# A change to a kernel

A Trainium2 kernel in raw Bass. Each change is traced through the code before it is run; then its result is given, and at the end why.

## The inputs

From the reference program:

~~~python
kernel_name = 'mk_decoder_postln_d1_seqx_r8_88abc5'
~~~

The reference program's inputs, by name, type and shape:

~~~text
x: float32 [4, 256, 256]
ctx_2048: float32 [4, 256, 256]
L0_attn_w_qkv: float32 [768, 256]
L0_attn_w_o: float32 [256, 256]
L0_xattn_Wh: float32 [2, 128, 128]
L0_xattn_wg_w: float32 [256, 256]
L0_xattn_wo_w: float32 [256, 256]
L0_xattn_gn_gamma: float32 [256]
L0_xattn_gn_beta: float32 [256]
L0_ffn_A: float32 [64, 16, 256]
L0_ffn_B: float32 [64, 256, 16]
L0_ffn_W: float32 [256, 256]
L0_ffn_bias: float32 [256]
~~~

## The kernel

This version passes the check below. Parts that the changes do not touch are left out, as marked.

~~~python
from contextlib import ExitStack
import concourse.bass as bass
from concourse import mybir
F32 = mybir.dt.float32
F32R = mybir.dt.float32r
BF16 = mybir.dt.bfloat16
U32 = mybir.dt.uint32
ALU = mybir.AluOpType
ACT = mybir.ActivationFunctionType
AX = mybir.AxisListType
P = 128
B, S, D = 4, 256, 256
KD = D // P
QT = S // P
NH, HD = 16, 16
XH = 2
EXP, RANK, TOPK = 64, 16, 4
ER = EXP * RANK
NEG = -3.0e38
HI = 3 * HD
HM = HI + 2
HB = 8
SG = 6
W_QK, W_V, W_O, W_H, W_G, W_O2, W_F = 0, 1024, 1536, 2048, 2304, 2816, 3328
W_N = 3840
W_CHUNKS = ((W_QK, W_V), (W_V, W_O), (W_O, W_N))
VW = 32
FFN_TILES = B * QT
def ffn_tile(u):
    q = u // 2
    return 2 * (q % 2) + u % 2, q // 2
def schedule():
    def norm(kind, n):
        return [(kind, n), ("pow", kind, n), ("norm", kind, n)]
    steps = [("xs", 0), ("qk", 0), ("xs", 1), ("v", 0), ("wr",), ("qk", 1), ("v", 1)]
    for g in range(SG):
        steps.append(("s", 0, g))
        if g == 2:
            steps.append(("xs", 2))
    steps += [("nm", 0), ("mt", 0)]
    for i in range(B):
        if i + 2 < B:
            steps.append(("qk", i + 2))
        if i >= 1:
            steps.append(("o", i - 1))
        for g in range(SG):
            if i + 1 < B:
                steps.append(("s", i + 1, g))
            steps.append(("t", i, g))
            if i >= 1 and g == 1:
                steps.append(("at", i - 1))
            if i >= 1 and g == 2:
                steps += [("wo", i - 1)] + norm("n1", i - 1)
            if g == 3 and i + 3 < B:
                steps.append(("xs", i + 3))
            if i >= 1 and g == 4:
                steps.append(("xt", i - 1))
        if i + 1 < B:
            steps.append(("nm", i + 1))
        if i >= 1:
            steps += [("gate", i - 1), ("xq", i - 1)]
        if i + 2 < B:
            steps.append(("v", i + 2))
        steps.append(("ot", i))
        if i + 1 < B:
            steps.append(("mt", i + 1))
    L = B - 1
    steps += [("o", L), ("cs", 0), ("cs", 1), ("at", L), ("xk", 0), ("wo", L)] + norm("n1", L)
    steps += [("xk", 1), ("xv", 0), ("xv", 1), ("xt", L), ("gate", L), ("xq", L), ("ab", 0), ("ab", 1), ("sx", 0),
              ("sx", 1), ("ra", 0), ("ra", 1), ("ab", 2), ("ab", 3),
              ("ox", 0), ("gs", 0), ("pow", "gs", 0), ("ox", 1), ("gs", 1), ("pow", "gs", 1), ("ga", 0, 0), ("ga", 0, 1),
              ("yt", 0), ("ga", 0, 2), ("ga", 0, 3), ("w2", 0), ("yt", 1)] + norm("n2", 0)
    steps += [("ga", 1, 0), ("ga", 1, 1), ("w2", 1), ("x2t", 0)] + norm("n2", 1)
    steps += [("yt", 2), ("ga", 1, 2), ("ga", 1, 3), ("ve", 0), ("w2", 2), ("x2t", 1), ("route", 0)] + norm("n2", 2)
    steps += [("pick", 0), ("yt", 3), ("ve", 1), ("sum", 0), ("spread", 0), ("w2", 3), ("x2t", 2), ("route", 1)]
    steps += norm("n2", 3) + [("pick", 1)]
    for u in range(2, FFN_TILES + 2):
        steps.append(("zt", u - 2))
        if u >= 3:
            steps.append(("norm", "n3", u - 3))
        if u < FFN_TILES:
            steps.append(("ve", u))
        if u == 2:
            steps.append(("x2t", 3))
        if u - 1 < FFN_TILES:
            steps += [("sum", u - 1), ("spread", u - 1)]
        if u < FFN_TILES:
            steps += [("route", u), ("pick", u)]
        steps += [("d", u - 2), ("n3", u - 2), ("pow", "n3", u - 2)]
    steps.append(("norm", "n3", FFN_TILES - 1))
    return steps
STEPS = schedule()
WIDE_SLOTS, NARROW_SLOTS = 3, 2
WIDE = [k for k in STEPS if k[0] in ("qk", "s", "t", "ot", "xk", "xv", "ox", "ve", "zt")]
NARROW = [k for step in STEPS for k in ([("o", step[1], t) for t in range(QT)] if step[0] == "o" else [step])
          if k[0] in ("v", "mt", "o", "at", "wo", "xt", "gate", "xq", "sx", "yt", "w2", "x2t", "d")]
SLOT = {k: n % WIDE_SLOTS for n, k in enumerate(WIDE)}
SLOT.update({k: n % NARROW_SLOTS for n, k in enumerate(NARROW)})
BEFORE = {k: WIDE[n - WIDE_SLOTS] for n, k in enumerate(WIDE) if n >= WIDE_SLOTS}
BEFORE.update({k: NARROW[n - NARROW_SLOTS] for n, k in enumerate(NARROW) if n >= NARROW_SLOTS})
NORMS = [k for k in STEPS if k[0] in ("n1", "gs", "n2", "n3")]
NORM_NO = {k: n for n, k in enumerate(NORMS)}
SETS = 3
SUMS = [k for k in NORMS if k[0] != "gs"]
SUM_NO = {k: n for n, k in enumerate(SUMS)}
def decoder_layer(nc, x, xT, cT, w, aT, bT, gam, bet, bias, decay, out):
    with ExitStack() as ctx:
        def sb(name, shape, dt=F32, stack=ctx):
            return stack.enter_context(nc.sbuf_tensor(name, shape, dt))
        def sem(name):
            return ctx.enter_context(nc.semaphore(name))
# ... lines 112 to 116 left out
        w_raw = sb("w_raw", [P, 4096])
        w_h = sb("w_h", [P, W_N], F32R)
        w_l = sb("w_l", [P, W_N], F32R)
        resid = sb("resid", [P, B, QT, D])
        act_raw = sb("act_raw", [P, KD, B * S])
        x1T_h = sb("x1T_h", [P, KD, S], F32R)
        x1T_l = sb("x1T_l", [P, KD, S], F32R)
        xq_h = sb("xq_h", [P, XH, B, S], F32R)
        xq_l = sb("xq_l", [P, XH, B, S], F32R)
        gb = sb("gb", [P, B, QT, D])
        gg = sb("gg", [P, B, QT, D])
# ... lines 128 to 139 left out
        aT_h = sb("aT_h", [P, KD, S], F32R)
        aT_l = sb("aT_l", [P, KD, S], F32R)
# ... lines 142 to 144 left out
        qk_h = sb("qk_h", [P, 4, S], F32R, att)
        qk_l = sb("qk_l", [P, 4, S], F32R, att)
        q_st = sb("q_st", [P, NH, S], F32R, att)
        k_st = sb("k_st", [P, NH, S], F32R, att)
        vs = [sb(f"vs{i}", [P, QT, NH, VW], F32, att) for i in range(2)]
        probs = sb("probs", [P, SG, 1024], F32, att)
        nm = sb("nm", [P, QT, NH], F32, att)
# ... lines 152 to 156 left out
        ea_l = sb("ea_l", [P, KD, ER], F32R)
        eb_h = sb("eb_h", [P, ER // P, D], F32R)
        eb_l = sb("eb_l", [P, ER // P, D], F32R)
        yT_h, yT_l = aT_h, aT_l
        ret = ExitStack()
        cT_h = sb("cT_h", [P, KD, B * S], F32R, ret)
        cT_l = sb("cT_l", [P, KD, B * S], F32R, ret)
# ... lines 164 to 177 left out
        n2 = sb("n2", [P, EXP])
# ... lines 179 to 181 left out
        route = [sb(f"route{i}", [P, EXP]) for i in range(2)]
# ... lines 183 to 187 left out
        wide_ps = [ctx.enter_context(nc.psum_tensor(f"wide{i}", [P, 1024], F32)) for i in range(WIDE_SLOTS)]
        narrow_ps = [ctx.enter_context(nc.psum_tensor(f"narrow{i}", [P, 512], F32)) for i in range(NARROW_SLOTS)]
        def wide(*key):
            return wide_ps[SLOT[key]]
        def narrow(*key):
            return narrow_ps[SLOT[key]]
        def flat(v):
            return v.rearrange("p k s -> p (k s)")
# ... lines 196 to 199 left out
        stacked = [sem(f"stacked{i}") for i in range(2)]
# ... lines 201 to 204 left out
        w_hi = [sem(f"w_hi{n}") for n in range(3)]
        w_lo = [sem(f"w_lo{n}") for n in range(3)]
        xT_hi, xT_lo, cT_hi, cT_lo, ab_hi, ab_lo = (sem(n) for n in ("xT_hi", "xT_lo", "cT_hi", "cT_lo", "ab_hi", "ab_lo"))
        full = {k: sem("pe_" + k) for k in ("qk", "v", "s", "mt", "t", "ot", "o", "at", "wo", "xt", "gate", "xq", "xk",
                                            "xv", "sx", "ox", "yt", "w2", "x2t", "ve", "zt", "d")}
        hi = {k: sem(k + "_hi") for k in ("qk", "at", "xt", "xq", "xk", "xv", "yt", "x2t", "zt")}
        lo = {k: sem(k + "_lo") for k in ("qk", "at", "xt", "xq", "xk", "xv", "yt", "x2t", "zt")}
        v_copied, maxed, nm_hi, nm_lo, nmT_copied, exped, cut_done, oT_copied, rden_done, attn_done = (
            sem(n) for n in ("v_copied", "maxed", "nm_hi", "nm_lo", "nmT_copied", "exped", "cut_done", "oT_copied",
                             "rden_done", "attn_done"))
# ... lines 215 to 218 left out
        abs_done, decayed, rA_hi, rA_lo, y_mul, y_done = (sem(n) for n in (
            "abs_done", "decayed", "rA_hi", "rA_lo", "y_mul", "y_done"))
# ... lines 221 to 242 left out
        def norm_tiles(key):
            return {"n1": 2, "gs": 4, "n2": 2, "n3": 1}[key[0]]
        def over(old):
            return normed[old[0]], norm_tiles(old) * (old[1] + 1)
        block = ctx.enter_context(nc.Block())
        @block.sync
        def _(sp):
            sp.dma_start(act_raw[:, :, 0:S], xT[:, :, 0:S]).then_inc(ld_x[0], 16)
            for b in range(1, B):
                sp.dma_start(act_raw[:, :, b * S:(b + 1) * S], xT[:, :, b * S:(b + 1) * S]).then_inc(ld_x[b], 16)
            for n, (dst, src) in enumerate(((gam_b, gam), (bet_b, bet), (bias_b, bias))):
                sp.dma_start(dst[:], src).then_inc(ld_vec[n], 16)
            sp.dma_start(resid[:], x).then_inc(ld_res, 16)
            def stack_scores(b):
                sp.wait_ge(hi["qk"], b + 1)
                sp.wait_ge(lo["qk"], b + 1)
                if b < 2:
                    sp.wait_ge(ones_ready, 2)
                else:
                    sp.wait_ge(full["t"], SG * (b - 1))
                for n, (q, k) in enumerate(((qk_h, qk_h), (qk_h, qk_l), (qk_l, qk_h))):
                    rows = slice(64 * (b % 2) + HD * n, 64 * (b % 2) + HD * (n + 1))
                    sp.dma_start(q_st[rows].bitcast(F32), q[:, 0:2, :].bitcast(F32)).then_inc(stacked[b % 2], 16)
                    sp.dma_start(k_st[rows].bitcast(F32), k[:, 2:4, :].bitcast(F32)).then_inc(stacked[b % 2], 16)
            def stack_max(b):
                sp.wait_ge(nmT_copied, b + 1)
                if b >= 2:
                    sp.wait_ge(full["t"], SG * (b - 1))
                row = 64 * (b % 2) + HI
                sp.dma_start(q_st[row:row + 2].bitcast(F32), nmT[:].bitcast(F32)).then_inc(nm_stacked[b % 2], 16)
            def after_wr():
                sp.wait_ge(w_lo[2], 1)
                sp.wait_ge(w_lo[1], 1)
                sp.wait_ge(w_lo[0], 1)
                sp.dma_start(w_raw[:, 0:2048], aT).then_inc(ld_a, 16)
                sp.dma_start(w_raw[:, 2048:4096], bT).then_inc(ld_b, 16)
            def after_split_x():
                sp.wait_ge(xT_lo, B)
                sp.dma_start(act_raw[:], cT).then_inc(ld_c, 16)
            def load_decay():
                sp.wait_ge(full["o"], 2 * B)
                sp.dma_start(dec[:], decay).then_inc(ld_dec, 16)
            def store(u):
                b, t = ffn_tile(u)
                sp.wait_ge(normed["n3"], u + 1)
                sp.dma_start(out[:, b, t, :], res[u % 2][:]).then_inc(stored[u % 2], 16)
            for step in STEPS:
                k, n = step[0], step[1:]
                if k == "qk":
                    stack_scores(*n)
                    if n[0] == 1:
                        after_wr()
                    if n[0] == B - 1:
                        after_split_x()
                elif k == "mt":
                    stack_max(*n)
                elif step == ("cs", 0):
# ... lines 300 to 302 left out
            for i in range(2):
                sp.wait_ge(stored[i], 16 * (FFN_TILES // 2))
        @block.scalar
        def _(act):
            for n, (a, b) in enumerate(W_CHUNKS):
                act.dma_start(w_raw[:, a:b], w[:, a:b]).then_inc(ld_w[n], 16)
            def w_split(n):
                a, b = W_CHUNKS[n]
                act.wait_ge(ld_w[n], 16)
                act.activation(w_h[:, a:b], w_raw[:, a:b], ACT.Copy).then_inc(w_hi[n], 1)
            def split_x(b):
                act.wait_ge(ld_x[b], 16)
                if b >= 2:
                    act.wait_ge(full["qk"], b - 1)
                    act.wait_ge(full["v"], b - 1)
                act.activation(xT_h[b % 2][:], act_raw[:, :, b * S:(b + 1) * S], ACT.Copy).then_inc(xT_hi, 1)
                if b < 2:
                    w_split(b)
            def split_hi(kind, n, dst, src):
                act.wait_ge(full[kind], n + 1)
                act.activation(dst, src, ACT.Copy).then_inc(hi[kind], 1)
            def qk(b):
                if b >= 1:
                    act.wait_ge(stacked[(b - 1) % 2], 96 * ((b - 1) // 2 + 1))
                split_hi("qk", b, qk_h[:], wide("qk", b)[:].rearrange("p (m s) -> p m s", m=4))
            def v(b):
                act.wait_ge(full["v"], b + 1)
                if b < 2:
                    act.wait_ge(v_ones, b + 1)
                else:
                    act.wait_ge(full["ot"], b - 1)
                act.activation(vs[b % 2][:].rearrange("p t h e -> p (t h) e")[:, :, 0:HD],
                               narrow("v", b)[:].rearrange("p (n d) -> p n d", d=HD), ACT.Copy)\
                   .then_inc(v_copied, 1)
            def mt(b):
                act.wait_ge(full["mt"], b + 1)
                if b >= 1:
                    act.wait_ge(nm_stacked[(b - 1) % 2], 16 * ((b - 1) // 2 + 1))
                act.activation(nmT[:], narrow("mt", b)[0:2 * NH, 0:S], ACT.Copy).then_inc(nmT_copied, 1)
            def t(b, g):
                act.wait_ge(full["t"], SG * b + g + 1)
                if b >= 1:
                    act.wait_ge(full["ot"], b)
                act.activation(probs[:, g, :], wide("t", b, g)[:], ACT.Exp, scale=HD ** -0.5).then_inc(exped, 1)
            def ot(b):
                act.wait_ge(full["ot"], b + 1)
                if b >= 1:
                    act.wait_ge(full["o"], 2 * b)
                act.activation(flat(oT[:]), wide("ot", b)[:], ACT.Copy).then_inc(oT_copied, 1)
            def at(b):
                if b >= 1:
                    act.wait_ge(full["wo"], b)
                split_hi("at", b, flat(aT_h[:]), narrow("at", b)[:])
            def xt(b):
                if b >= 1:
                    act.wait_ge(full["xq"], b)
                split_hi("xt", b, flat(x1T_h[:]), narrow("xt", b)[:])
            def gate(b):
                act.wait_ge(full["gate"], b + 1)
                act.activation(flat(gb[:, b]), narrow("gate", b)[:], ACT.Relu).then_inc(gated, 1)
            def xq(b):
                split_hi("xq", b, xq_h[:, :, b, :], narrow("xq", b)[:].rearrange("p (h s) -> p h s", h=XH))
            def split_context(c):
                if c == 0:
                    act.wait_ge(ld_c, 16)
                    act.wait_ge(full["o"], 2 * B)
                    act.activation(ones_r[:], ident[:], ACT.Copy, scale=0.0, bias=1.0).then_inc(ones_r_ready, 1)
                v_ = slice(c * 512, c * 512 + 512)
                act.activation(cT_h[:, :, v_], act_raw[:, :, v_], ACT.Copy).then_inc(cT_hi, 1)
            def xk(c):
                split_hi("xk", c, xk_h[:, :, c * 512:c * 512 + 512], wide("xk", c)[:].rearrange("p (h s) -> p h s", h=XH))
            def xv(c):
                act.wait_ge(full["xv"], c + 1)
                for n in range(2):
                    act.activation(xv_h[:, :, :, 2 * c + n, :],
                                   wide("xv", c)[:, n * 512:n * 512 + 512].rearrange("p (t h e) -> p t h e", t=QT, h=XH),
                                   ACT.Copy).then_inc(hi["xv"], 1)
            def experts_hi(n):
                act.wait_ge((ld_a, ld_b)[n // 2], 16)
                dst = ea_h[:, n] if n < 2 else flat(eb_h[:, 4 * n - 8:4 * n - 4])
                act.activation(dst, w_raw[:, n * 1024:(n + 1) * 1024], ACT.Copy).then_inc(ab_hi, 1)
            def sx(h):
                act.wait_ge(full["sx"], h + 1)
                act.activation(mag[:, h], narrow("sx", h)[:, 0:384], ACT.Abs).then_inc(abs_done, 1)
            def normalise(key, j, dst, src):
                i = NORM_NO[key] % SETS
                act.wait_ge(shift_done, NORM_NO[key] + 1)
                act.activation(dst, src, ACT.Identity, bias=shift[i][:, j:j + 1], scale=rstd[i][:, j:j + 1])\
                   .then_inc(normed[key[0]], 1)
            def norm(kind, n):
                for j in range(norm_tiles((kind, n))):
                    src = pre[SUM_NO[kind, n] % 2][:, j]
                    if kind == "n1":
                        dst = resid[:, n, j]
                    elif kind == "n2":
                        b, tt = ffn_tile(2 * n + j)
                        dst = resid[:, b, tt]
                    else:
                        if n >= 2:
                            act.wait_ge(stored[n % 2], 16 * (n // 2))
                        dst = res[n % 2][:]
                    normalise((kind, n), j, dst, src)
            def ga(tt, b):
                if B * tt + b >= 2:
                    act.wait_ge(y_mul, B * tt + b - 1)
                o = wide("ox", tt)[:].rearrange("p (h b e) -> p b h e", h=XH, b=B)[:, b]
                normalise(("gs", tt), b, attn[:, b % 2].rearrange("p (h e) -> p h e", h=XH), o)
            def yt(q):
                if q >= 1:
                    act.wait_ge(full["w2"], q)
                split_hi("yt", q, flat(yT_h[:]), narrow("yt", q)[:])
            def x2t(q):
                act.wait_ge(full["ox"], 2)
                split_hi("x2t", q, flat(x2T_h[:, q]), narrow("x2t", q)[:])
            def ve(u):
                act.wait_ge(full["ve"], u + 1)
                act.wait_ge(y_done, 2 * B)
                if u >= 1:
                    act.wait_ge(n2_done, u)
                act.activation(sq[:], wide("ve", u)[:], ACT.Square).then_inc(squared, 1)
                if u >= 2:
                    act.wait_ge(v_done, u - 1)
                act.activation(vc[u % 2][:], wide("ve", u)[:], ACT.Copy, scale=1.0 / TOPK ** 2).then_inc(vc_done, 1)
            def zt(u):
                if u >= 1:
                    act.wait_ge(full["d"], u)
                split_hi("zt", u, flat(zT_h[:]), wide("zt", u)[:])
            parts = {"xs": split_x, "wr": lambda: w_split(2), "qk": qk, "v": v, "mt": mt, "t": t, "ot": ot, "at": at,
                     "norm": norm, "xt": xt, "gate": gate, "xq": xq, "cs": split_context, "xk": xk, "xv": xv,
                     "ab": experts_hi, "sx": sx, "ga": ga, "yt": yt, "x2t": x2t, "ve": ve, "zt": zt}
            for step in STEPS:
# ... lines 434 to 436 left out
        def _(pool):
# ... lines 438 to 454 left out
            for i in range(2):
                pool.memset(k_st[64 * i + 32:64 * i + 64].bitcast(F32), 1.0).then_inc(ones_ready, 1)
                pool.wait_ge(ones_ready, i + 1)
            def low(dst, src, high, s):
                pool.tensor_tensor(dst, src, high.bitcast(F32), ALU.subtract).then_inc(s, 1)
            def wr():
                a, b = W_CHUNKS[2]
                pool.wait_ge(w_hi[2], 1)
                low(w_l[:, a:b], w_raw[:, a:b], w_h[:, a:b], w_lo[2])
            def cut(b, g):
                pool.wait_ge(exped, SG * b + g + 1)
                v = probs[:, g, :].rearrange("p (h q) -> p h q", q=S if g < 4 else P)[:, :, 0:P]
                pool.affine_select(out=v, in_=v, pattern=[[0, 4 if g < 4 else 8], [1, P]], compare_op=ALU.is_ge,
                                   fill=0.0, base=0, channel_multiplier=-1).then_inc(cut_done, 1)
            def power(key):
                no, n = NORM_NO[key], norm_tiles(key)
                i = no % SETS
                pool.wait_ge(var_done, no + 1)
                pool.tensor_tensor(rstd[i][:, 0:n], var_eps[i][:, 0:n], neg_half[:, 0:n], ALU.pow).then_inc(rstd_done, 1)
                pool.wait_ge(neg_done, no + 1)
                pool.wait_ge(rstd_done, no + 1)
                pool.tensor_tensor(shift[i][:, 0:n], neg_mean[i][:, 0:n], rstd[i][:, 0:n], ALU.mult)\
                    .then_inc(shift_done, 1)
            def gate(b):
                pool.wait_ge(gated, b + 1)
                if b == 0:
                    pool.wait_ge(ld_vec[0], 16)
                    pool.wait_ge(ld_vec[1], 16)
                pool.tensor_tensor(gg[:, b], gb[:, b], gam_b[:].unsqueeze(1).broadcast_to([P, QT, D]), ALU.mult)\
                    .then_inc(gg_done, 1)
                pool.wait_ge(gg_done, b + 1)
                pool.tensor_tensor(gb[:, b], gb[:, b], bet_b[:].unsqueeze(1).broadcast_to([P, QT, D]), ALU.mult)\
                    .then_inc(gb_done, 1)
            def experts_lo(n):
                pool.wait_ge(ab_hi, n + 1)
                dst, high = (ea_l[:, n], ea_h[:, n]) if n < 2 else (
                    flat(v_[:, 4 * n - 8:4 * n - 4]) for v_ in (eb_l, eb_h))
                low(dst, w_raw[:, n * 1024:(n + 1) * 1024], high, ab_lo)
            def ga(tt, b):
                pool.wait_ge(y_mul, B * tt + b + 1)
                pool.tensor_tensor(gg[:, b, tt], gg[:, b, tt], gb[:, b, tt], ALU.add).then_inc(y_done, 1)
            def add_bias(q):
                pool.wait_ge(full["x2t"], q + 1)
                if q == 0:
                    pool.wait_ge(ld_vec[2], 16)
                for j in range(2):
                    b, tt = ffn_tile(2 * q + j)
                    pool.tensor_tensor(resid[:, b, tt], resid[:, b, tt], bias_b[:], ALU.add).then_inc(biased, 1)
            def pick(u):
                pool.wait_ge(routed, u + 1)
                pool.wait_ge(vc_done, u + 1)
                v = vc[u % 2][:].rearrange("p (a r) -> p a r", r=RANK)
                pool.tensor_tensor(v, v, route[u % 2][:].unsqueeze(2).broadcast_to([P, EXP, RANK]), ALU.mult)\
                    .then_inc(picked, 1)
            def spread(u):
                pool.wait_ge(v_done, u + 1)
                if u >= 2:
                    pool.wait_ge(full["zt"], u - 1)
                pool.tensor_tensor(z[u % 2][:].rearrange("p (a r) -> p a r", r=RANK),
                                   route[u % 2][:].unsqueeze(2).broadcast_to([P, EXP, RANK]),
                                   vr[u % 2][:].unsqueeze(1).broadcast_to([P, EXP, RANK]), ALU.mult).then_inc(z_done, 1)
            parts = {"wr": wr, "t": cut, "pow": lambda *key: power(key), "gate": gate, "ab": experts_lo, "ga": ga, "x2t": add_bias, "pick": pick,
                     "spread": spread}
            for step in STEPS:
                if step[0] in parts:
                    parts[step[0]](*step[1:])
        @block.vector
        def _(dve):
            count = {"added": 0, "stat": 0, "mv": 0}
            def low(dst, src, high, s):
                dve.tensor_tensor(dst, src, high.bitcast(F32), ALU.subtract).then_inc(s, 1)
            def split_lo(kind, n, dst, src, high):
                dve.wait_ge(hi[kind], n + 1)
                low(dst, src, high, lo[kind])
            def w_low(n):
                a, b = W_CHUNKS[n]
                dve.wait_ge(w_hi[n], 1)
                low(w_l[:, a:b], w_raw[:, a:b], w_h[:, a:b], w_lo[n])
            def split_x(b):
                dve.wait_ge(xT_hi, b + 1)
                low(xT_l[b % 2][:], act_raw[:, :, b * S:(b + 1) * S], xT_h[b % 2][:], xT_lo)
                if b < 2:
                    w_low(b)
            def qk(b):
                split_lo("qk", b, qk_l[:], wide("qk", b)[:].rearrange("p (m s) -> p m s", m=4), qk_h[:])
            def row_max(b, g):
                dve.wait_ge(full["s"], SG * b + g + 1)
                if g < 2:
                    dst, keys = nm[:, 0, 8 * g:8 * g + 8], P
                else:
                    dst, keys = nm[:, 1, 4 * (g - 2):4 * (g - 2) + 4], S
                if b >= 1 and g == 0:
                    dve.wait_ge(nm_lo, b)
                dve.tensor_reduce(dst, wide("s", b, g)[:].rearrange("p (h k) -> p h k", k=keys), AX.X, ALU.max,
                                  negate=True).then_inc(maxed, 1)
            def split_max(b):
                dve.wait_ge(maxed, SG * (b + 1))
                if b >= 1:
                    dve.wait_ge(full["mt"], b)
                dve.tensor_copy(nm_hl[:, :, 0, :], nm[:]).then_inc(nm_hi, 1)
                dve.wait_ge(nm_hi, b + 1)
                low(nm_hl[:, :, 1, :], nm[:], nm_hl[:, :, 0, :], nm_lo)
# ... lines 557 to 581 left out
            def add_stats(key, psum, old):
                i, n = SUM_NO[key] % 2, norm_tiles(key)
                if SUM_NO[key] >= 2:
                    dve.wait_ge(*over(SUMS[SUM_NO[key] - 2]))
                dve.tensor_tensor(pre[i][:, 0:n], psum, old, ALU.add).then_inc(added, 1)
                count["added"] += 1
                dve.wait_ge(added, count["added"])
                statistics(key, [pre[i][:, j] for j in range(n)], 1e-5)
            def at(b):
                split_lo("at", b, flat(aT_l[:]), narrow("at", b)[:], flat(aT_h[:]))
            def n1(b):
                dve.wait_ge(full["wo"], b + 1)
                if b == 0:
                    dve.wait_ge(ld_res, 16)
                add_stats(("n1", b), narrow("wo", b)[:].rearrange("p (t d) -> p t d", t=QT), resid[:, b])
            def xt(b):
                split_lo("xt", b, flat(x1T_l[:]), narrow("xt", b)[:], flat(x1T_h[:]))
            def xq(b):
                split_lo("xq", b, xq_l[:, :, b, :], narrow("xq", b)[:].rearrange("p (h s) -> p h s", h=XH),
                         xq_h[:, :, b, :])
            def split_context(c):
                v = slice(c * 512, c * 512 + 512)
                dve.wait_ge(cT_hi, c + 1)
                low(cT_l[:, :, v], act_raw[:, :, v], cT_h[:, :, v], cT_lo)
            def xk(c):
                v = slice(c * 512, c * 512 + 512)
                split_lo("xk", c, xk_l[:, :, v], wide("xk", c)[:].rearrange("p (h s) -> p h s", h=XH), xk_h[:, :, v])
            def xv(c):
                for n in range(2):
                    b = 2 * c + n
                    split_lo("xv", b, xv_l[:, :, :, b, :],
                             wide("xv", c)[:, n * 512:n * 512 + 512].rearrange("p (t h e) -> p t h e", t=QT, h=XH),
                             xv_h[:, :, :, b, :])
            def retention_weights(h):
                if h == 0:
                    dve.wait_ge(ld_dec, 16)
                dve.wait_ge(abs_done, h + 1)
                dve.tensor_tensor(mag[:, h], mag[:, h], dec[:, h], ALU.mult).then_inc(decayed, 1)
                dve.wait_ge(decayed, h + 1)
                dve.tensor_scalar(rA_h[:, h], mag[:, h], 1.0, None, ALU.max).then_inc(rA_hi, 1)
                dve.wait_ge(rA_hi, h + 1)
                dve.scalar_tensor_tensor(out=rA_l[:, h], in0=mag[:, h], scalar=1.0, in1=rA_h[:, h].bitcast(F32),
                                         op0=ALU.max, op1=ALU.subtract).then_inc(rA_lo, 1)
            def gs(t):
                dve.wait_ge(full["ox"], t + 1)
                v = wide("ox", t)[:].rearrange("p (h b e) -> p b h e", h=XH, b=B)
                statistics(("gs", t), [v[:, b] for b in range(B)], 1e-3)
            def ga(t, b):
                dve.wait_ge(normed["gs"], B * t + b + 1)
                dve.wait_ge(gb_done, b + 1)
                dve.tensor_tensor(gg[:, b, t], gg[:, b, t], attn[:, b % 2], ALU.mult).then_inc(y_mul, 1)
            def yt(q):
                split_lo("yt", q, flat(yT_l[:]), narrow("yt", q)[:], flat(yT_h[:]))
            def n2_(q):
                t, b0 = q // 2, 2 * (q % 2)
                dve.wait_ge(full["w2"], q + 1)
                add_stats(("n2", q), narrow("w2", q)[:].rearrange("p (t d) -> p t d", t=2), resid[:, b0:b0 + 2, t])
            def x2t(q):
                split_lo("x2t", q, flat(x2T_l[:, q]), narrow("x2t", q)[:], flat(x2T_h[:, q]))
            def route_tile(u):
# ... lines 642 to 657 left out
            def sum_picked(u):
                dve.wait_ge(picked, u + 1)
                if u >= 2:
                    dve.wait_ge(z_done, u - 1)
                dve.tensor_reduce(vr[u % 2][:], vc[u % 2][:].rearrange("p (a r) -> p r a", r=RANK), AX.X, ALU.add)\
                   .then_inc(v_done, 1)
            def zt(u):
                split_lo("zt", u, flat(zT_l[:]), wide("zt", u)[:], flat(zT_h[:]))
            def n3(u):
                b, t = ffn_tile(u)
                dve.wait_ge(full["d"], u + 1)
                dve.wait_ge(biased, u + 1)
                add_stats(("n3", u), narrow("d", u)[:, 0:D].unsqueeze(1), resid[:, b, t:t + 1])
            parts = {"xs": split_x, "qk": qk, "s": row_max, "nm": split_max, "o": o, "at": at, "n1": n1, "xt": xt,
                     "xq": xq, "cs": split_context, "xk": xk, "xv": xv, "ra": retention_weights, "gs": gs, "ga": ga,
                     "yt": yt, "n2": n2_, "x2t": x2t, "route": route_tile, "sum": sum_picked, "zt": zt, "n3": n3}
            for step in STEPS:
# ... lines 675 to 677 left out
        def _(pe):
            def take(*key):
                if key in BEFORE:
                    pe.wait_ge(*released(BEFORE[key]))
            def three(dst, wh, wl, xh, xl, start, stop):
                pe.matmul(dst, wh, xh, start=start, stop=False)
                pe.matmul(dst, wh, xl, start=False, stop=False)
                return pe.matmul(dst, wl, xh, start=False, stop=stop)
            def qk(b):
                take("qk", b)
                pe.wait_ge(xT_lo, b + 1)
                if b == 0:
                    pe.wait_ge(w_lo[0], 1)
                for m in range(4):
                    for k in range(KD):
                        c = W_QK + k * 512 + m * P
                        mm = three(wide("qk", b)[:, m * S:(m + 1) * S], w_h[:, c:c + P], w_l[:, c:c + P],
                                   xT_h[b % 2][:, k], xT_l[b % 2][:, k], k == 0, k == KD - 1)
                mm.then_inc(full["qk"], 1)
            def by_weights(kind, n, xh, xl, col):
                take(kind, n)
                for t in range(2):
                    for k in range(KD):
                        c = col + k * D
                        mm = three(narrow(kind, n)[:, t * D:(t + 1) * D], xh[:, k, t * P:(t + 1) * P],
                                   xl[:, k, t * P:(t + 1) * P], w_h[:, c:c + D], w_l[:, c:c + D], k == 0, k == KD - 1)
                mm.then_inc(full[kind], 1)
            def v(b):
                if b == 0:
                    pe.wait_ge(w_lo[1], 1)
                by_weights("v", b, xT_h[b % 2], xT_l[b % 2], W_V)
# ... lines 709 to 725 left out
            def mt(b):
                take("mt", b)
                pe.wait_ge(nm_lo, b + 1)
                for t in range(QT):
                    mm = pe.transpose(narrow("mt", b)[0:2 * NH, t * P:(t + 1) * P],
                                      nm_hl[:, t].rearrange("p a h -> p (a h)").bitcast(F32), ident[:])
                mm.then_inc(full["mt"], 1)
            def t(b, g):
                take("t", b, g)
                if g == 0:
                    pe.wait_ge(nm_stacked[b % 2], 16 * (b // 2 + 1))
                rows = slice(64 * (b % 2), 64 * (b % 2) + HM)
                kt, heads, q0 = (0, range(4 * g, 4 * g + 4), 0) if g < 4 else (1, range(8 * g - 32, 8 * g - 24), P)
                for n, h in enumerate(heads):
                    mm = pe.matmul(wide("t", b, g)[:, n * (S - q0):(n + 1) * (S - q0)], k_st[rows, h, kt * P:(kt + 1) * P],
                                   q_st[rows, h, q0:S], start=True, stop=True)
                mm.then_inc(full["t"], 1)
# ... lines 743 to 758 left out
            def o(b):
                pe.wait_ge(oT_copied, b + 1)
                for t in range(QT):
                    take("o", b, t)
                    for g in range(4):
                        mm = pe.transpose(narrow("o", b, t)[:, g * P:(g + 1) * P], oT[:, g, t * P:(t + 1) * P], ident[:])
                    mm.then_inc(full["o"], 1)
            def turn(kind, n, tiles):
                take(kind, n)
                for k in range(KD):
                    for t in range(2):
                        mm = pe.transpose(narrow(kind, n)[:, k * S + t * P:k * S + (t + 1) * P],
                                          tiles[t][:, k * P:(k + 1) * P], ident[:])
                mm.then_inc(full[kind], 1)
            def at(b):
                pe.wait_ge(attn_done, 2 * b + 2)
                turn("at", b, [attn[:, t] for t in range(QT)])
            def wo(b):
                pe.wait_ge(lo["at"], b + 1)
                if b == 0:
                    pe.wait_ge(w_lo[2], 1)
                by_weights("wo", b, aT_h, aT_l, W_O)
            def xt(b):
                pe.wait_ge(normed["n1"], 2 * b + 2)
                turn("xt", b, [resid[:, b, t] for t in range(QT)])
            def gate(b):
                pe.wait_ge(lo["xt"], b + 1)
                by_weights("gate", b, x1T_h, x1T_l, W_G)
            def xq(b):
                take("xq", b)
                for h in range(XH):
                    c = W_H + h * P
                    mm = three(narrow("xq", b)[:, h * S:(h + 1) * S], w_h[:, c:c + P], w_l[:, c:c + P],
                               x1T_h[:, h], x1T_l[:, h], True, True)
                mm.then_inc(full["xq"], 1)
            def xk(c):
                take("xk", c)
                pe.wait_ge(cT_lo, c + 1)
                for h in range(XH):
                    w0 = W_H + h * P
                    mm = three(wide("xk", c)[:, h * 512:(h + 1) * 512], w_h[:, w0:w0 + P], w_l[:, w0:w0 + P],
                               cT_h[:, h, c * 512:(c + 1) * 512], cT_l[:, h, c * 512:(c + 1) * 512], True, True)
                mm.then_inc(full["xk"], 1)
            def xv(c):
                take("xv", c)
                for n in range(4):
                    s0 = c * 512 + n * P
                    for h in range(XH):
                        w0 = W_H + h * P
                        mm = three(wide("xv", c)[:, n * 256 + h * P:n * 256 + (h + 1) * P], cT_h[:, h, s0:s0 + P],
                                   cT_l[:, h, s0:s0 + P], w_h[:, w0:w0 + P], w_l[:, w0:w0 + P], True, True)
                mm.then_inc(full["xv"], 1)
# ... lines 811 to 822 left out
            def ox(t):
# ... lines 824 to 826 left out
                for h in range(XH):
# ... lines 828 to 834 left out
                    else:
                        mm = three(dst, rA_h[:, h, 256:384], rA_l[:, h, 256:384], v1h, v1l, False, True)
                mm.then_inc(full["ox"], 1)
            def yt(q):
                t_, b0 = q // 2, 2 * (q % 2)
                pe.wait_ge(y_done, B * t_ + b0 + 2)
                turn("yt", q, [gg[:, b0 + j, t_] for j in range(2)])
            def w2(q):
                pe.wait_ge(lo["yt"], q + 1)
                by_weights("w2", q, yT_h, yT_l, W_O2)
            def x2t(q):
                t_, b0 = q // 2, 2 * (q % 2)
                pe.wait_ge(normed["n2"], 2 * q + 2)
                turn("x2t", q, [resid[:, b0 + j, t_] for j in range(2)])
            def ve(u):
                q, j = u // 2, u % 2
                take("ve", u)
                pe.wait_ge(lo["x2t"], q + 1)
                if u == 0:
                    pe.wait_ge(ab_lo, 2)
                for c in range(2):
                    for k in range(KD):
                        mm = three(wide("ve", u)[:, c * 512:(c + 1) * 512], x2T_h[:, q, k, j * P:(j + 1) * P],
                                   x2T_l[:, q, k, j * P:(j + 1) * P], ea_h[:, k, c * 512:(c + 1) * 512],
                                   ea_l[:, k, c * 512:(c + 1) * 512], k == 0, k == KD - 1)
                mm.then_inc(full["ve"], 1)
            def zt(u):
                take("zt", u)
                pe.wait_ge(z_done, u + 1)
                for k in range(ER // P):
                    mm = pe.transpose(wide("zt", u)[:, k * P:(k + 1) * P], z[u % 2][:, k * P:(k + 1) * P], ident[:])
                mm.then_inc(full["zt"], 1)
# ... lines 867 to 898 left out
def kernel(x, ctx_2048, L0_attn_w_qkv, L0_attn_w_o, L0_xattn_Wh, L0_xattn_wg_w, L0_xattn_wo_w, L0_xattn_gn_gamma,
# ... lines 900 to 903 left out
    def rows(a):
        a = np.asarray(a)
        return a.reshape(a.shape[0] // P, P, a.shape[1]).transpose(1, 0, 2)
    def flat(a):
        return a.reshape(P, -1)
    def heads(a):
        return np.asarray(a).reshape(HB, 2, HD, D).transpose(1, 2, 0, 3).reshape(D, D)
# ... lines 911 to 928 left out
    args = [nc.dram_tensor(k, v.shape, mybir.dt.from_np(v.dtype), kind="ExternalInput").ap() for k, v in arrays.items()]
    args.append(nc.dram_tensor("out_dram", (P, B, QT, D), F32, kind="ExternalOutput").ap())
# ... lines 931 to 935 left out
~~~

## The check

Each version is built for the chip and then run in the instruction-level simulator with its race detector on. The run must end, and the outputs must be finite and agree with the reference within bounds. A version can fail by a data race, a semaphore race, a deadlock, NaN or inf, wrong values, a read of memory that it has not written, or a refusal by the build. The simulator fills memory that was never written with NaN and refuses most reads of bytes that still belong to an earlier tile. The race detector takes semaphore waits and drains, with what follows from them, as order. Queue order serves between TensorE's matmuls and transposes, except in the row-tile case below; on another engine it does not order a compute instruction's write after an earlier compute instruction's read, whatever the distance. It also counts as data races, when nothing orders them, two engines on one PSUM bank and 32-partition quadrant, reads included; two matmuls from different row tiles of one tiling mode into one bank and quadrant; and two Pool instructions in which different Q7 cores both read or both write the same 16 partitions, the cores being counted from each operand's start partition. A wait on an engine's compute instruction covers its earlier compute instructions. Most reads of SBUF or PSUM bytes last written under another tensor's name are refused, padding included.

## Change 1, to the kernel above

~~~diff
--- before.py
+++ after.py
@@ -30,58 +30,55 @@
     q = u // 2
     return 2 * (q % 2) + u % 2, q // 2
 def schedule():
-    def norm(kind, n):
-        return [(kind, n), ("pow", kind, n), ("norm", kind, n)]
-    steps = [("xs", 0), ("qk", 0), ("xs", 1), ("v", 0), ("wr",), ("qk", 1), ("v", 1)]
-    for g in range(SG):
-        steps.append(("s", 0, g))
-        if g == 2:
-            steps.append(("xs", 2))
-    steps += [("nm", 0), ("mt", 0)]
+    steps = [("xs", 0), ("ws", 0), ("ws", 1), ("qk", 0), ("stack", 0), ("xs", 1), ("v", 0), ("qk", 1), ("stack", 1),
+             ("v", 1), ("xs", 2)]
+    steps += [("s", 0, g) for g in range(SG)] + [("nm", 0), ("s", 1, 0), ("s", 1, 1), ("mt", 0), ("ws", 2)]
     for i in range(B):
+        for g in range(SG):
+            if g == 0 and i + 2 < B:
+                steps.append(("qk", i + 2))
+            steps.append(("t", i, g))
+            if i + 1 < B and g + 2 < SG:
+                steps.append(("s", i + 1, g + 2))
+            if i + 1 < B and g == 3:
+                steps.append(("nm", i + 1))
+            if i >= 1:
+                steps += {0: [("o", i - 1)], 1: [("at", i - 1)], 2: [("wo", i - 1), ("n1", i - 1), ("pow", "n1", i - 1)],
+                          4: [("norm", "n1", i - 1)]}.get(g, [])
+            if g == 2 and i + 3 < B:
+                steps.append(("xs", i + 3))
+        if i + 1 < B:
+            steps.append(("mt", i + 1))
         if i + 2 < B:
-            steps.append(("qk", i + 2))
+            steps.append(("stack", i + 2))
+        if i == 0:
+            steps += [("le",), ("lc",)]
         if i >= 1:
-            steps.append(("o", i - 1))
-        for g in range(SG):
-            if i + 1 < B:
-                steps.append(("s", i + 1, g))
-            steps.append(("t", i, g))
-            if i >= 1 and g == 1:
-                steps.append(("at", i - 1))
-            if i >= 1 and g == 2:
-                steps += [("wo", i - 1)] + norm("n1", i - 1)
-            if g == 3 and i + 3 < B:
-                steps.append(("xs", i + 3))
-            if i >= 1 and g == 4:
-                steps.append(("xt", i - 1))
-        if i + 1 < B:
-            steps.append(("nm", i + 1))
-        if i >= 1:
-            steps += [("gate", i - 1), ("xq", i - 1)]
+            steps.append(("xt", i - 1))
         if i + 2 < B:
             steps.append(("v", i + 2))
         steps.append(("ot", i))
-        if i + 1 < B:
-            steps.append(("mt", i + 1))
+        if i >= 1:
+            steps += [("xq", i - 1), ("gate", i - 1)]
+        if i + 2 < B:
+            steps += [("s", i + 2, 0), ("s", i + 2, 1)]
     L = B - 1
-    steps += [("o", L), ("cs", 0), ("cs", 1), ("at", L), ("xk", 0), ("wo", L)] + norm("n1", L)
-    steps += [("xk", 1), ("xv", 0), ("xv", 1), ("xt", L), ("gate", L), ("xq", L), ("ab", 0), ("ab", 1), ("sx", 0),
-              ("sx", 1), ("ra", 0), ("ra", 1), ("ab", 2), ("ab", 3),
-              ("ox", 0), ("gs", 0), ("pow", "gs", 0), ("ox", 1), ("gs", 1), ("pow", "gs", 1), ("ga", 0, 0), ("ga", 0, 1),
-              ("yt", 0), ("ga", 0, 2), ("ga", 0, 3), ("w2", 0), ("yt", 1)] + norm("n2", 0)
-    steps += [("ga", 1, 0), ("ga", 1, 1), ("w2", 1), ("x2t", 0)] + norm("n2", 1)
-    steps += [("yt", 2), ("ga", 1, 2), ("ga", 1, 3), ("ve", 0), ("w2", 2), ("x2t", 1), ("route", 0)] + norm("n2", 2)
-    steps += [("pick", 0), ("yt", 3), ("ve", 1), ("sum", 0), ("spread", 0), ("w2", 3), ("x2t", 2), ("route", 1)]
-    steps += norm("n2", 3) + [("pick", 1)]
+    steps += [("o", L), ("at", L), ("cs", 0), ("wo", L), ("n1", L), ("xk", 0), ("pow", "n1", L), ("cs", 1), ("ab", 0),
+              ("xv", 0), ("norm", "n1", L), ("xt", L), ("xk", 1), ("xq", L), ("xv", 1), ("gate", L), ("ab", 1),
+              ("sx", 0), ("sx", 1), ("ra", 0), ("ra", 1), ("ab", 2), ("ox", 0), ("gs", 0), ("pow", "gs", 0), ("ox", 1),
+              ("gs", 1), ("pow", "gs", 1), ("ab", 3)]
+    steps += [("ga", 0, b) for b in range(B)]
+    steps += [("yt", 0), ("yt", 1), ("w2", 0), ("n2", 0), ("pow", "n2", 0)] + [("ga", 1, b) for b in range(B)]
+    steps += [("w2", 1), ("n2", 1), ("pow", "n2", 1), ("yt", 2), ("norm", "n2", 0), ("yt", 3), ("x2t", 0), ("w2", 2),
+              ("n2", 2), ("pow", "n2", 2), ("norm", "n2", 1), ("w2", 3), ("x2t", 1), ("n2", 3), ("pow", "n2", 3),
+              ("ve", 0), ("route", 0), ("pick", 0), ("norm", "n2", 2), ("ve", 1), ("x2t", 2), ("sum", 0), ("spread", 0),
+              ("route", 1), ("pick", 1), ("norm", "n2", 3), ("x2t", 3)]
     for u in range(2, FFN_TILES + 2):
         steps.append(("zt", u - 2))
         if u >= 3:
             steps.append(("norm", "n3", u - 3))
         if u < FFN_TILES:
             steps.append(("ve", u))
-        if u == 2:
-            steps.append(("x2t", 3))
         if u - 1 < FFN_TILES:
             steps += [("sum", u - 1), ("spread", u - 1)]
         if u < FFN_TILES:
@@ -157,7 +154,7 @@
         ea_l = sb("ea_l", [P, KD, ER], F32R)
         eb_h = sb("eb_h", [P, ER // P, D], F32R)
         eb_l = sb("eb_l", [P, ER // P, D], F32R)
-        yT_h, yT_l = aT_h, aT_l
+        yT_h, yT_l = (aT_h, x1T_h), (aT_l, x1T_l)
         ret = ExitStack()
         cT_h = sb("cT_h", [P, KD, B * S], F32R, ret)
         cT_l = sb("cT_l", [P, KD, B * S], F32R, ret)
@@ -255,28 +252,29 @@
             sp.dma_start(resid[:], x).then_inc(ld_res, 16)
             def stack_scores(b):
                 sp.wait_ge(hi["qk"], b + 1)
-                sp.wait_ge(lo["qk"], b + 1)
                 if b < 2:
                     sp.wait_ge(ones_ready, 2)
                 else:
                     sp.wait_ge(full["t"], SG * (b - 1))
-                for n, (q, k) in enumerate(((qk_h, qk_h), (qk_h, qk_l), (qk_l, qk_h))):
-                    rows = slice(64 * (b % 2) + HD * n, 64 * (b % 2) + HD * (n + 1))
-                    sp.dma_start(q_st[rows].bitcast(F32), q[:, 0:2, :].bitcast(F32)).then_inc(stacked[b % 2], 16)
-                    sp.dma_start(k_st[rows].bitcast(F32), k[:, 2:4, :].bitcast(F32)).then_inc(stacked[b % 2], 16)
+                base, signal = 64 * (b % 2), stacked[b % 2]
+                for n, (stack, part) in enumerate(((q_st, qk_h[:, 0:2]), (k_st, qk_h[:, 2:4]), (q_st, qk_h[:, 0:2]),
+                                                   (k_st, qk_h[:, 2:4]), (k_st, qk_l[:, 2:4]), (q_st, qk_l[:, 0:2]))):
+                    if n == 4:
+                        sp.wait_ge(lo["qk"], b + 1)
+                    row = base + HD * (0, 0, 1, 2, 1, 2)[n]
+                    sp.dma_start(stack[row:row + HD].bitcast(F32), part.bitcast(F32)).then_inc(signal, 16)
             def stack_max(b):
                 sp.wait_ge(nmT_copied, b + 1)
                 if b >= 2:
                     sp.wait_ge(full["t"], SG * (b - 1))
                 row = 64 * (b % 2) + HI
                 sp.dma_start(q_st[row:row + 2].bitcast(F32), nmT[:].bitcast(F32)).then_inc(nm_stacked[b % 2], 16)
-            def after_wr():
-                sp.wait_ge(w_lo[2], 1)
-                sp.wait_ge(w_lo[1], 1)
-                sp.wait_ge(w_lo[0], 1)
+            def load_experts():
+                for n in range(3):
+                    sp.wait_ge(w_lo[n], 1)
                 sp.dma_start(w_raw[:, 0:2048], aT).then_inc(ld_a, 16)
                 sp.dma_start(w_raw[:, 2048:4096], bT).then_inc(ld_b, 16)
-            def after_split_x():
+            def load_context():
                 sp.wait_ge(xT_lo, B)
                 sp.dma_start(act_raw[:], cT).then_inc(ld_c, 16)
             def load_decay():
@@ -288,12 +286,12 @@
                 sp.dma_start(out[:, b, t, :], res[u % 2][:]).then_inc(stored[u % 2], 16)
             for step in STEPS:
                 k, n = step[0], step[1:]
-                if k == "qk":
+                if k == "stack":
                     stack_scores(*n)
-                    if n[0] == 1:
-                        after_wr()
-                    if n[0] == B - 1:
-                        after_split_x()
+                elif k == "le":
+                    load_experts()
+                elif k == "lc":
+                    load_context()
                 elif k == "mt":
                     stack_max(*n)
                 elif step == ("cs", 0):
@@ -316,8 +314,6 @@
                     act.wait_ge(full["qk"], b - 1)
                     act.wait_ge(full["v"], b - 1)
                 act.activation(xT_h[b % 2][:], act_raw[:, :, b * S:(b + 1) * S], ACT.Copy).then_inc(xT_hi, 1)
-                if b < 2:
-                    w_split(b)
             def split_hi(kind, n, dst, src):
                 act.wait_ge(full[kind], n + 1)
                 act.activation(dst, src, ACT.Copy).then_inc(hi[kind], 1)
@@ -355,7 +351,7 @@
                 split_hi("at", b, flat(aT_h[:]), narrow("at", b)[:])
             def xt(b):
                 if b >= 1:
-                    act.wait_ge(full["xq"], b)
+                    act.wait_ge(full["gate"], b)
                 split_hi("xt", b, flat(x1T_h[:]), narrow("xt", b)[:])
             def gate(b):
                 act.wait_ge(full["gate"], b + 1)
@@ -408,15 +404,14 @@
                 o = wide("ox", tt)[:].rearrange("p (h b e) -> p b h e", h=XH, b=B)[:, b]
                 normalise(("gs", tt), b, attn[:, b % 2].rearrange("p (h e) -> p h e", h=XH), o)
             def yt(q):
-                if q >= 1:
-                    act.wait_ge(full["w2"], q)
-                split_hi("yt", q, flat(yT_h[:]), narrow("yt", q)[:])
+                if q >= 2:
+                    act.wait_ge(full["w2"], q - 1)
+                split_hi("yt", q, flat(yT_h[q % 2][:]), narrow("yt", q)[:])
             def x2t(q):
                 act.wait_ge(full["ox"], 2)
                 split_hi("x2t", q, flat(x2T_h[:, q]), narrow("x2t", q)[:])
             def ve(u):
                 act.wait_ge(full["ve"], u + 1)
-                act.wait_ge(y_done, 2 * B)
                 if u >= 1:
                     act.wait_ge(n2_done, u)
                 act.activation(sq[:], wide("ve", u)[:], ACT.Square).then_inc(squared, 1)
@@ -427,7 +422,7 @@
                 if u >= 1:
                     act.wait_ge(full["d"], u)
                 split_hi("zt", u, flat(zT_h[:]), wide("zt", u)[:])
-            parts = {"xs": split_x, "wr": lambda: w_split(2), "qk": qk, "v": v, "mt": mt, "t": t, "ot": ot, "at": at,
+            parts = {"xs": split_x, "ws": w_split, "qk": qk, "v": v, "mt": mt, "t": t, "ot": ot, "at": at,
                      "norm": norm, "xt": xt, "gate": gate, "xq": xq, "cs": split_context, "xk": xk, "xv": xv,
                      "ab": experts_hi, "sx": sx, "ga": ga, "yt": yt, "x2t": x2t, "ve": ve, "zt": zt}
             for step in STEPS:
@@ -457,10 +452,11 @@
                 pool.wait_ge(ones_ready, i + 1)
             def low(dst, src, high, s):
                 pool.tensor_tensor(dst, src, high.bitcast(F32), ALU.subtract).then_inc(s, 1)
-            def wr():
-                a, b = W_CHUNKS[2]
-                pool.wait_ge(w_hi[2], 1)
-                low(w_l[:, a:b], w_raw[:, a:b], w_h[:, a:b], w_lo[2])
+            def w_low(n):
+                if n == 2:
+                    a, b = W_CHUNKS[n]
+                    pool.wait_ge(w_hi[n], 1)
+                    low(w_l[:, a:b], w_raw[:, a:b], w_h[:, a:b], w_lo[n])
             def cut(b, g):
                 pool.wait_ge(exped, SG * b + g + 1)
                 v = probs[:, g, :].rearrange("p (h q) -> p h q", q=S if g < 4 else P)[:, :, 0:P]
@@ -490,9 +486,6 @@
                 dst, high = (ea_l[:, n], ea_h[:, n]) if n < 2 else (
                     flat(v_[:, 4 * n - 8:4 * n - 4]) for v_ in (eb_l, eb_h))
                 low(dst, w_raw[:, n * 1024:(n + 1) * 1024], high, ab_lo)
-            def ga(tt, b):
-                pool.wait_ge(y_mul, B * tt + b + 1)
-                pool.tensor_tensor(gg[:, b, tt], gg[:, b, tt], gb[:, b, tt], ALU.add).then_inc(y_done, 1)
             def add_bias(q):
                 pool.wait_ge(full["x2t"], q + 1)
                 if q == 0:
@@ -513,7 +506,7 @@
                 pool.tensor_tensor(z[u % 2][:].rearrange("p (a r) -> p a r", r=RANK),
                                    route[u % 2][:].unsqueeze(2).broadcast_to([P, EXP, RANK]),
                                    vr[u % 2][:].unsqueeze(1).broadcast_to([P, EXP, RANK]), ALU.mult).then_inc(z_done, 1)
-            parts = {"wr": wr, "t": cut, "pow": lambda *key: power(key), "gate": gate, "ab": experts_lo, "ga": ga, "x2t": add_bias, "pick": pick,
+            parts = {"ws": w_low, "t": cut, "pow": lambda *key: power(key), "gate": gate, "ab": experts_lo, "x2t": add_bias, "pick": pick,
                      "spread": spread}
             for step in STEPS:
                 if step[0] in parts:
@@ -527,14 +520,13 @@
                 dve.wait_ge(hi[kind], n + 1)
                 low(dst, src, high, lo[kind])
             def w_low(n):
-                a, b = W_CHUNKS[n]
-                dve.wait_ge(w_hi[n], 1)
-                low(w_l[:, a:b], w_raw[:, a:b], w_h[:, a:b], w_lo[n])
+                if n < 2:
+                    a, b = W_CHUNKS[n]
+                    dve.wait_ge(w_hi[n], 1)
+                    low(w_l[:, a:b], w_raw[:, a:b], w_h[:, a:b], w_lo[n])
             def split_x(b):
                 dve.wait_ge(xT_hi, b + 1)
                 low(xT_l[b % 2][:], act_raw[:, :, b * S:(b + 1) * S], xT_h[b % 2][:], xT_lo)
-                if b < 2:
-                    w_low(b)
             def qk(b):
                 split_lo("qk", b, qk_l[:], wide("qk", b)[:].rearrange("p (m s) -> p m s", m=4), qk_h[:])
             def row_max(b, g):
@@ -630,8 +622,10 @@
                 dve.wait_ge(normed["gs"], B * t + b + 1)
                 dve.wait_ge(gb_done, b + 1)
                 dve.tensor_tensor(gg[:, b, t], gg[:, b, t], attn[:, b % 2], ALU.mult).then_inc(y_mul, 1)
+                dve.wait_ge(y_mul, B * t + b + 1)
+                dve.tensor_tensor(gg[:, b, t], gg[:, b, t], gb[:, b, t], ALU.add).then_inc(y_done, 1)
             def yt(q):
-                split_lo("yt", q, flat(yT_l[:]), narrow("yt", q)[:], flat(yT_h[:]))
+                split_lo("yt", q, flat(yT_l[q % 2][:]), narrow("yt", q)[:], flat(yT_h[q % 2][:]))
             def n2_(q):
                 t, b0 = q // 2, 2 * (q % 2)
                 dve.wait_ge(full["w2"], q + 1)
@@ -668,7 +662,7 @@
                 dve.wait_ge(full["d"], u + 1)
                 dve.wait_ge(biased, u + 1)
                 add_stats(("n3", u), narrow("d", u)[:, 0:D].unsqueeze(1), resid[:, b, t:t + 1])
-            parts = {"xs": split_x, "qk": qk, "s": row_max, "nm": split_max, "o": o, "at": at, "n1": n1, "xt": xt,
+            parts = {"xs": split_x, "ws": w_low, "qk": qk, "s": row_max, "nm": split_max, "o": o, "at": at, "n1": n1, "xt": xt,
                      "xq": xq, "cs": split_context, "xk": xk, "xv": xv, "ra": retention_weights, "gs": gs, "ga": ga,
                      "yt": yt, "n2": n2_, "x2t": x2t, "route": route_tile, "sum": sum_picked, "zt": zt, "n3": n3}
             for step in STEPS:
@@ -782,10 +776,10 @@
                 pe.wait_ge(normed["n1"], 2 * b + 2)
                 turn("xt", b, [resid[:, b, t] for t in range(QT)])
             def gate(b):
-                pe.wait_ge(lo["xt"], b + 1)
                 by_weights("gate", b, x1T_h, x1T_l, W_G)
             def xq(b):
                 take("xq", b)
+                pe.wait_ge(lo["xt"], b + 1)
                 for h in range(XH):
                     c = W_H + h * P
                     mm = three(narrow("xq", b)[:, h * S:(h + 1) * S], w_h[:, c:c + P], w_l[:, c:c + P],
@@ -841,7 +835,7 @@
                 turn("yt", q, [gg[:, b0 + j, t_] for j in range(2)])
             def w2(q):
                 pe.wait_ge(lo["yt"], q + 1)
-                by_weights("w2", q, yT_h, yT_l, W_O2)
+                by_weights("w2", q, yT_h[q % 2], yT_l[q % 2], W_O2)
             def x2t(q):
                 t_, b0 = q // 2, 2 * (q % 2)
                 pe.wait_ge(normed["n2"], 2 * q + 2)
~~~

### Trace

1. Hunks in order.
   - `schedule`: new order; `ws`, `stack`, `le` and `lc` become steps.
   - `yT_h, yT_l`: pairs alternating `aT_*` and `x1T_*`.
   - SP: `stack_scores` waits for `lo["qk"]` only before its fifth DMA; row order changes; expert and context loads get their own steps.
   - ACT: weight splits leave `split_x`; `xt` waits on `full["gate"]`; `yt` waits `q - 1` from q=2; `ve` loses `y_done`.
   - Pool: `w_low` handles chunk 2 only; its `ga` goes.
   - DVE: `w_low` handles chunks 0 and 1; `ga` also adds `gb`; `yt` alternates buffers.
   - PE: the `lo["xt"]` wait moves from `gate` to `xq`; `w2` picks `q % 2`.

2. Weights. ACT runs xs0, ws0, ws1, qk0. DVE waits `w_hi[0]`, then `w_hi[1]`. PE `qk(0)` waits `w_lo[0]`, `v(0)` waits `w_lo[1]`, `wo(0)` waits `w_lo[2]`, and Pool raises that at ws2. Does `aT` overwrite `w_raw` too soon? `load_experts` waits all three `w_lo`, each following its high read. Closed.

3. `stack_scores`. Rows over n=0..5 are 0, 0, 16, 32, 16, 32 from the base: q gets h, h, l and k gets h, l, h in the three blocks. That is the old layout. Six DMAs of 16 give 96, the count ACT uses. The low parts follow the wait at n=4. Can ACT overwrite `qk_h` while DVE still subtracts it? `qk(b+1)` waits for 96, including DMAs after `lo["qk"]`, so no. For b=2, `full["t"] >= 6` covers the old slot 0 reads; b=3 needs 12.

4. SP queue: stack0, stack1, mt0, mt1, stack2, le, lc, mt2, stack3, mt3. `lc` needs `xT_lo >= 4`; xs3 is at i=0, g=2, ahead of it, and needs qk and v counts of 2. `qk(3)` on ACT needs `stacked[0] >= 192`; stack2 ends i=0 while qk3 opens i=1. No cycle.

5. Maximum buffers. s(1,0) follows nm0 and waits `nm_lo >= 1`. At g=3, s(i+1,5) precedes nm(i+1), which needs `maxed >= 6(i+2)`. nm1 waits `full["mt"] >= 1` and mt0 is earlier; nm2 needs mt1, which ended i=0. s(2,0) follows nm1. Closed.

6. Narrow slots at i=1 run o(0,0), o(0,1), at0, wo0, mt2, xt0, v3, xq0, gate0. Predecessors two back are mt1, v2, o(0,0), o(0,1), at0, wo0, mt2, xt0, v3. Could gate0 wait on a later event? ACT `v(3)` waits `full["ot"] >= 2`, and PE issues ot1 before xq0. Each consumer is earlier in `STEPS`. The body of `released` is unseen.

7. Is PE `gate` reading unfinished `x1T`? Both in the loop and the tail, `xq` is ahead of `gate` on PE, and `xq(b)` waits `lo["xt"] >= b+1`. Since gate is now the last reader, ACT's `full["gate"] >= b` is the right guard; DVE writes `x1T_l` only after the later `hi["xt"]`.

8. Tail wide order: xk0, xv0, xk1, xv1, ox0, ox1, ve0, ve1. `xv` has no printed `cT_lo` wait. xv0 follows xk0 (`cT_lo >= 1`) and xv1 follows xk1 (`cT_lo >= 2`) on PE. Three-back predecessors: xk1 takes ot3, xv1 xk0, ox0 xv0, ox1 xk1, ve0 xv1, ve1 ox0; all consumers come earlier. Context writes over the attention region follow `full["o"] >= 8`. `ab` 0 comes after cs0 on ACT, so it inherits that wait.

9. Alternating yT. Shapes are both `[P, KD, S]` F32R. yt0 writes `aT_h`: ACT has passed norm n1(3), whose statistics follow `full["wo"] >= 4`. yt1 writes `x1T_h`: ACT's `gate(3)` already waited `full["gate"] >= 4`. yt2 waits w2 count 1 and yt3 count 2, the readers of the same buffers. DVE low writes follow each high, and `w2(q)` waits `lo["yt"] >= q+1`.

10. DVE `ga`: product increments `y_mul`, wait `4t+b+1`, then add increments `y_done`. That closes the same-engine read after write. `gb_done` follows `gg_done` on Pool, so both inputs exist. ACT reuses `attn[b % 2]` after `y_mul >= 4t+b-1`: ga(0,2) needs 1, ga(1,0) needs 3. PE yt0 needs `y_done >= 2`, yt1 4, yt2 6, yt3 8. DVE n2(0), between the two `ga` groups, needs w2(0), which needs only yt0 and its own slot. No cycle.

11. Does dropping `y_done` from ACT `ve` open a race on storage? `full["ve"] >= 1` comes from PE after yt3, which waited `y_done >= 8`, and DVE's `x2t` follows all `ga` work. The order survives.

12. Norm buffers. n2 0..3 are sums 4..7. n2(2) needs norm n2(0), n2(3) needs norm n2(1), n3(0) needs norm n2(2): all precede. In three sets, n2(0) reuses n1(3), n2(1) gs0, n2(2) gs1, n2(3) n2(0). `over` gives full tile counts; the guard inside `statistics` is unseen.

13. Narrow tail: yt0, yt1, w2(0), w2(1), yt2, yt3, x2t0, w2(2), w2(3), x2t1, x2t2, x2t3, d0. w2(3) needs x2t0 split; x2t1 needs n2(2); x2t2 needs n2(3). All are earlier. Pool bias x2t3 now precedes zt0, and n3 waits `biased >= u+1`.

14. PSUM. Slots are distinct banks, and stacked row tiles at partitions 0 and 64 meet in a bank only through a `take` release. ACT `ga` reads ox after `shift_done`, hence after DVE's statistics. The Trainium skill's PSUM page forbids two engines in one bank and quadrant together; these waits separate them.

15. No fault follows from the printed lines. The riskiest new access is yt1 writing `x1T_h`; ACT's `full["gate"] >= 4` closes it. The forecast is a pass, with residual doubt in the omitted `released` and `statistics`.

Verdict before the run: it passes the check (chance of passing: 86 in 100).

### Result

The version passed the check.

## Why change 1 passed

A near version failed with a data race:

~~~text
RaceCondition: Single-core race (core 0)
READ(x1T_h) without proper synchronization with prior op WRITE(x1T_h) which is Activation instruction #52, but this READ is only synchronized with Activation instructions through #51.
Prior Instruction I-264 : ACT Activation wait:S[pe_xt]>=2 out=[dt.float32r@x1T_h_set:[[512, 128], [1, 512]]] in=[dt.float32@narrow1_set:[[512, 128], [1, 512]], 0, 1, 0] func=ActivationFunctionType.Copy  update:S[xt_hi]++1
[cut]
~~~

From that version to this one:

~~~diff
--- before.py
+++ after.py
@@ -352,5 +352,5 @@
             def xt(b):
                 if b >= 1:
-                    act.wait_ge(full["xq"], b)
+                    act.wait_ge(full["gate"], b)
                 split_hi("xt", b, flat(x1T_h[:]), narrow("xt", b)[:])
             def gate(b):
@@ -777,8 +777,8 @@
                 turn("xt", b, [resid[:, b, t] for t in range(QT)])
             def gate(b):
-                pe.wait_ge(lo["xt"], b + 1)
                 by_weights("gate", b, x1T_h, x1T_l, W_G)
             def xq(b):
                 take("xq", b)
+                pe.wait_ge(lo["xt"], b + 1)
                 for h in range(XH):
                     c = W_H + h * P
~~~

The easiest place to break is the read of `x1T_h` and `x1T_l`. The new schedule puts `("xq", i - 1)` before `("gate", i - 1)`, so `xq` is now the first reader on PE and `gate` the last.

The passing version puts `pe.wait_ge(lo["xt"], b + 1)` in `xq`. `lo["xt"]` follows `hi["xt"]` through DVE, so it covers both halves. `gate` comes later on PE and inherits the wait. `act.wait_ge(full["gate"], b)` guards the next overwrite after the last reader. A wait on `full["xq"]` would not by itself cover `gate`'s reads (not run by itself), though `split_hi` also waits `full["xt"] >= b+1`, which PE raises after `gate(b-1)`.

The near version kept the read wait in `gate`. Its message names the write with `wait:S[pe_xt]>=2`, which is `xt(1)`. The reader is cut, but is likely `xq(1)`. `xq(0)` was probably covered by chance: its narrow slot's predecessor is `xt(0)`, after `v(3)` in between. With no `v` at i=2, `xq(1)` follows `mt(3)` in its slot, and that release says nothing of `xt(1)`. The body of `released` is not printed, so this part is likely only.

The deciding rule comes from the message: a read needs a wait that covers the other engine's write. The Trainium skill's overview page also says that engines synchronize only through semaphores.

On a chip. No chip run of this version is shown, and a pass in the simulator leaves that open.

The trace in hindsight. The forecast was right. Step 7 decided it: it found `xq` first and `gate` last, with a matching wait at each end.

Step 4 is false in "stack2 ends i=0" and step 5 in "mt1, which ended i=0". The last step of i=0 is `("s", 2, 1)`; both named steps still precede i=1.

Step 10 is false in "needs only yt0 and its own slot". PE issues yt1 before w2(0), and yt1 waits `y_done >= 4`, which the four `ga(0, b)` before n2(0) supply.

Steps 6, 8 and 14 leaned on the unseen `released`, and step 12 on the unseen `statistics`. The result settles both doubts for this version in the simulator.

To carry over. When a reorder swaps two readers of one buffer on an engine, check that the wait for the data sits in the new first reader and that the overwrite waits for the new last one. Test a trip whose slot predecessor is not the producer, since a slot wait can cover the others by chance.
